# A change to a kernel

A Trainium2 kernel in raw Bass for eight cores. Each change is traced through the code before it is run; then its result is given, and at the end why.

## The inputs

From the reference program:

~~~python
kernel_name = 'mk_cond_resid_d2_seqx_r8_f7ff6c'
~~~

The reference program's inputs, by name, type and shape, before any split over the cores:

~~~text
x: float32 [128, 32, 512]
itok_B_78_3631: int32 [128]
itok_B_2_6: int32 [128]
L0_cond_log_dt: float32 [32]
L0_cond_C: float32 [32, 64, 2]
L0_cond_log_A_real: float32 [32, 64]
L0_cond_A_imag: float32 [32, 64]
L0_cond_D: float32 [32]
L1_cond_W_gate: float32 [1376, 512]
L1_cond_W_up: float32 [1376, 512]
L1_cond_W_down: float32 [512, 1376]
L1_cond_A_gate: float32 [1, 16, 16, 512]
L1_cond_B_gate: float32 [1, 16, 1376, 16]
L1_cond_A_up: float32 [1, 16, 16, 512]
L1_cond_B_up: float32 [1, 16, 1376, 16]
L1_cond_A_down: float32 [1, 16, 16, 1376]
L1_cond_B_down: float32 [1, 16, 512, 16]
~~~

## The kernel

This version passes the check below. Parts that the changes do not touch are left out, as marked.

~~~python
from contextlib import ExitStack
import concourse.bass as bass
from concourse import mybir
F32 = mybir.dt.float32
F16 = mybir.dt.float16
I32 = mybir.dt.int32
ALU = mybir.AluOpType
ACT = mybir.ActivationFunctionType
P = 128
CORES = 8
NB_ALL, NH, NL = 128, 32, 512
NB = NB_ALL // CORES
TOK = NB * NH
NST = 64
FF = 1376
R = 16
NAD = 16
KL = NL // P
FT = (FF + P - 1) // P
G4 = 4
NGRP = NB // G4
GT = G4 * NH
NPAIR = NB // 2
PT = 2 * NH
CA, CC = 16, 32
NE = CA + CC
CHUNK = 64
KZ = 2 * CHUNK + NL
STRIP = KZ - CHUNK
HG = 8
NHG = NH // HG
HQ = HG // 2
XCOL = KL * NB
S_K, S_X, S_W, S_T, S_ACT, S_T2 = 256.0, 8.0, 256.0, 4.0, 4.0, 2.0
G_SCALE = S_X * S_W
Y_SCALE = S_K * S_X
O_SCALE = S_ACT * S_W
assert S_T * S_W == 0.5 * G_SCALE and S_T2 * S_W == 0.5 * O_SCALE
TWO_PI = 6.283185307179586
PI_HI = 6.28125
PI_LO = TWO_PI - PI_HI
INV_HI = 0.15915493667125702
INV_LO = 1 / TWO_PI - INV_HI
TURN = 6.283185
# ... lines 45 to 47 left out
MAGIC = 12582912.0
EXP_C = [0.00139411, 0.00836917, 0.04166635, 0.16666505, 0.5, 1.0]
WP = 2 * KL * P
WD0 = 2 * KL * FF
NW = WD0 + FT * NL
PIECES = [(m * WP, min(WP, WD0 - m * WP)) for m in range(FT)]
PIECES += [(c, min(WP, NW - c)) for c in range(WD0, NW, WP)]
NRAW, NGU = 3, 4
EARLY = 5
SPLIT_AT = [[5], [6], [7], [8], [9], [10, 11], [12], [13], [14, 15], [16], []]
ORDER = list(range(EARLY)) + [i for s in SPLIT_AT for i in s]
assert sorted(ORDER) == list(range(len(PIECES))) and len(SPLIT_AT) == FT
C_PAR, C_D = 0, 5 * NH
C_LAG = C_D + NH
C_LPOS = C_LAG + NE
C_TMASK = C_LPOS + XCOL
C_HPI = C_TMASK + GT
C_BIAS2 = C_HPI + 1
C_SIGN = C_BIAS2 + 1
C_QUARTER = C_SIGN + 1
C_ONE = C_QUARTER + 1
C_ID = C_ONE + CA
N_SMALL = C_ID + P
NIDX = 2 + NGRP
N_INT = NB + 2 * NIDX
PASSES = ((0, 0), (1, 0), (0, 1))
NEARLY = 3
BANKS = ((0, 1), (2, 3), (6, 7), (5, 4))
WARM = 28
AHEAD = 8
DOWN_BANK = (4, 0, 1, 2, 3)
AD_BEFORE = (7, 8, 9)
AD_PARTS = ((0, 1), (2, 3), (4, 5), (6, 7), (8, 9), (10,))
def build(nc, small, ints, xr, xa, wall, a_tab, b_tab, ad_tab, bd_tab, out):
    ctx = ExitStack()
    with ctx:
        def sb(name, shape, dt):
            return ctx.enter_context(nc.sbuf_tensor(name, shape, dt))
        def sem(name):
            return ctx.enter_context(nc.semaphore(name))
        kd = nc.dram_tensor("kd", [NHG * 2, KZ * HG], F16, kind="Internal").ap()
# ... lines 89 to 100 left out
        stage = sb("stage", [P, 2 * 2 * 2 * FF], F16)
# ... lines 102 to 112 left out
        XR = NH * 4 * NB * 2
        xr_hl = early[:, 0:2 * XR].rearrange("p (e h n) -> p e h n", e=2, h=NH)
        xr_h, xr_l = xr_hl[:, 0], xr_hl[:, 1]
# ... lines 116 to 119 left out
        o1 = 2 * FT * TOK
        sg = early[:, o1:o1 + 4 * TOK].bitcast(F32).rearrange("p (s n) -> p s n", s=2)
        kd_zeros = tf[0:2 * NHG].rearrange("p q n -> p (q n)").bitcast(F16)[:, 0:(P - 1) * HG]
        xr_raw = stage[0:CHUNK, 0:2 * XR].bitcast(F32)
        b_dense = stage[:, :].rearrange("p (s e f) -> p s e f", s=2, e=2)
        ad_rows = stage[:, 0:4 * FF].bitcast(F32).rearrange("p (i n) -> p i n", i=2)
        bd_raw = stage[:, 4 * FF:4 * FF + 2 * NGRP * NL].bitcast(F32).rearrange("p (q n) -> p q n", q=NGRP)
# ... lines 127 to 133 left out
        kt = bp[:].rearrange("p j g f -> p (j g f)").bitcast(F32)
        kt0 = [0]
        A_RAW = 2 * 2 * NL
        def table(n):
            kt0[0] += HG * n
            assert kt0[0] <= NPAIR * FF - A_RAW
            return kt[:, kt0[0] - HG * n:kt0[0]].rearrange("p (h n) -> p h n", h=HG)
        theta, turns, sin_t, mag = [[table(NE) for _ in range(NHG)] for _ in range(4)]
        cos_t, g1, g2 = [[table(CA) for _ in range(NHG)] for _ in range(3)]
        fac2 = [table(CC) for _ in range(NHG)]
        a_rows = kt[:, NPAIR * FF - A_RAW:].rearrange("p (i n) -> p i n", i=2)
        FAC1, FAC2 = slice(0, CA), slice(CA, NE)
        c0 = [0]
        def col(n=NH):
            c0[0] += n
            assert c0[0] <= 62 * NH
            return chain[:, c0[0] - n:c0[0]]
# ... lines 151 to 154 left out
        lags = small_sb[:, C_LAG:C_LPOS]
# ... lines 156 to 164 left out
        eg_k, eg_r, eg_p, u3, eg_o, t_im = [col() for _ in range(6)]
        d_re, d_im, den, u1, u2, a_re2 = [col() for _ in range(6)]
# ... lines 167 to 172 left out
        def term(x4, o, i):
            return x4[:, (2 * o + i) * NH:(2 * o + i + 1) * NH]
        ps = ctx.enter_context(nc.psum_tensor("ps", [P, 8, 512], F32))
        K_BANK = (0, 1, 2, 3)
        Y_BANK = (6, 4, 6, 4)
        A_BANK = (4, 0)
        DOWN_AFTER = [max(m for m in range(FT) if DOWN_BANK[k] in BANKS[m % len(BANKS)]) for k in range(2)]
        T_BANK, T2_BANK = 4, 5
        HALVES = (slice(0, NHG // 2), slice(NHG // 2, NHG))
        T2_AFTER = max(m for m in range(FT) if T2_BANK in BANKS[m % len(BANKS)])
        s_par, s_small, s_gbd = [sem(n) for n in ("parameters_in", "small_in", "bd_in")]
        s_ga, s_gad = [[sem(f"{n}_in{i}") for i in range(2)] for n in ("a", "ad")]
        s_xa = [sem(f"x_in{g}") for g in range(NHG)]
        s_xr = [sem(f"xr_in{i}") for i in range(NHG)]
        s_w = [sem(f"w_in{i}") for i in range(NRAW)]
        s_gb = [sem(f"b_in{i}") for i in range(2)]
        s_idx, s_zero, s_issued = sem("idx_ready"), sem("zeros_ready"), sem("gather_issued")
        s_v, s_a = sem("vector_step"), sem("trig_ready")
        s_mag, s_exp = sem("decay_exponents_ready"), sem("decays_ready")
        s_theta, s_fac2 = sem("angles_ready"), sem("second_factors_ready")
        s_k, s_kh, s_kl = [sem(n) for n in ("kernels_summed", "kernel_high", "kernel_low")]
        s_kz = sem("kernel_zeros_stored")
        s_kw = [sem(f"kernel_stored{i}") for i in range(NHG)]
        s_strip = [sem(f"strips_in{i}") for i in range(NHG)]
        s_xrh, s_xrs, s_xrc = [sem(n) for n in ("xr_high", "xr_scaled", "xr_copied")]
        s_xrl, s_xrd = sem("xr_low"), sem("last_xr_low")
        s_y, s_ym, s_x1, s_xh, s_xl = [sem(n) for n in ("conv_done", "conv_masked", "x1_ready", "x1_high", "x1_low")]
        s_yl, s_ys = sem("conv_low_copied"), sem("conv_parts_summed")
        s_wh, s_wl = sem("w_high"), sem("w_low")
# ... lines 202 to 213 left out
        N_SMALL_DMA = 2
        B_PACKS = (3 * 4, 2 * 4)
        def fsize(m):
            return min(P, FF - m * P)
        def raw_view(i):
            n = PIECES[ORDER[i]][1]
            return wraw[:, i % NRAW, 0:n]
        def split_views(i):
            p = ORDER[i]
            c, n = PIECES[p]
            if p < FT:
                return wgu[:, p % NGU, 0, 0:n], wgu[:, p % NGU, 1, 0:n]
            return wd[:, 0, c - WD0:c - WD0 + n], wd[:, 1, c - WD0:c - WD0 + n]
        def split_count(piece):
            return ORDER.index(piece) + 1
        def conv_sums(g, e):
            banks = ps[:, Y_BANK[g]:Y_BANK[g] + 2, :].rearrange("p j (n e b) -> p (j n) e b", e=2, b=NB)
            return banks[:, :, e]
        def turned_a(i, half):
            return ps[:, A_BANK[i] + half, :].rearrange("p (k n) -> p k n", k=2)
        def a_part(e, i, half):
            return a_hl[:, e, 2 * half:2 * half + 2, 2 * i:2 * i + 2].rearrange("p k q g b r -> p k (q g b r)")
        def late_pair(blk, jq):
            return (blk * 4 + jq + 1) * 2 * FF > 2 * (NPAIR * FF - A_RAW)
        def group_x1(g):
            return x1[:, g].rearrange("p j k h b -> p (j k h b)")
        def group_xs(g, e):
            return xs[:, e, g].rearrange("p j k h b -> p (j k h b)")
        def tokens(x):
            return x.rearrange("p (h b) -> p h b", b=NB)
        def adapters(x, q):
            return tokens(x)[:, :, q * G4:(q + 1) * G4]
        def by_quads(x):
            return x.rearrange("p (g n) -> p g n", n=HQ * NB)
        def pair_t(t, ph):
            return t.rearrange("p (q f) (h b) -> p q f h b", f=2, b=2)[:, :, ph]
        def pair_cols(t, ph):
            return t.rearrange("p q (h b) -> p q h b", b=G4)[:, :, :, 2 * ph:2 * ph + 2]
        def ad_round(i):
            return range(4 * i, min(4 * i + 4, FT))
        def ad_bank(m):
            return BANKS[(AD_BEFORE[m // 4] + 2) % len(BANKS)][m % 4 // 2]
        def turned_ad(ms):
            n = len(ms) * P * 2
            return ps[0:fsize(ms[0]), ad_bank(ms[0]), 0:n].rearrange("p (q n) -> p q n", n=G4 * R)
        def ad_part(e, ms):
            return ad_hl[0:fsize(ms[0]), ms[0]:ms[-1] + 1, :, e].rearrange("p m q b r -> p (m q) (b r)")
        def kernel_store(eng, i):
            dst = bass.AP(kd.tensor, (i * 2 * KZ + P - 1) * HG, [[CC * HG, CA], [KZ * HG, 2], [1, CC * HG]])
            eng.dma_start(dst, khl[:, i].rearrange("a e c h -> a e (c h)")).then_inc(s_kw[i], 16)
        def strip_load(eng, g, e):
            src = bass.AP(kd.tensor, (g * 2 + e) * KZ * HG, [[HG, CHUNK], [1, STRIP * HG]])
            eng.dma_start(strips[g][e * CHUNK:(e + 1) * CHUNK].rearrange("p n h -> p (n h)"),
                          src).then_inc(s_strip[g], 16)
        block = ctx.enter_context(nc.Block())
        V = {}
        @block.vector
        def _(dve):
            v = nc.vector
            at = V
            def op(name, ins):
                at[name] = len(at) + 1
                ins.then_inc(s_v, 1)
            def after(name):
                dve.wait_ge(s_v, at[name])
            def bc(x, m):
                return x.unsqueeze(2).to_broadcast([x.shape[0], x.shape[1], m])
# ... lines 281 to 294 left out
            def fill():
                if between:
                    name, emit = between.pop(0)
                    if name == "c00":
                        dve.wait_ge(s_small, 16 * N_SMALL_DMA)
                    if name in needs:
                        after(needs[name])
                    op(name, emit())
# ... lines 303 to 343 left out
            def decay_step():
                name, before, emit = decay.pop(0)
                after(before)
                op(name, emit())
# ... lines 348 to 362 left out
            after("m5")
            op("t_im", stt(t_im, u2, INV_LO, t_im, ALU.mult, ALU.add))
            decay_step()
            def turn(i):
                dve.wait_ge(s_theta, i + 1)
                op(f"round_a{i}", ts(turns[i][:, :, FAC1], theta[i][:, :, FAC1], MAGIC, None, ALU.add))
                op(f"round_b{i}", ts(turns[i][:, :, FAC2], theta[i][:, :, FAC2], quarter, MAGIC, ALU.add, ALU.add))
            def fraction(i):
                after(f"round_b{i}")
                op(f"turn{i}", stt(theta[i], turns[i], MAGIC, theta[i], ALU.subtract, ALU.subtract))
            def size(i):
                after(f"turn{i}")
                op(f"size{i}", stt(turns[i][:, :, FAC1], theta[i][:, :, FAC1], -1.0, theta[i][:, :, FAC1],
                                   ALU.mult, ALU.max))
            after("t_im")
            op("s1", ts(u1, t_im, MAGIC, None, ALU.add))
            decay_step()
            after("s1")
            op("th1", stt(th1, u1, MAGIC, t_im, ALU.subtract, ALU.subtract))
            decay_step()
            after("th1")
# ... lines 384 to 393 left out
            decay_step()
            size(0)
            decay_step()
            after("a2")
            op("minus_a_re", ts(term(a4, 1, 1), are, -1.0, None, ALU.mult))
            op("den", v.reciprocal(den, u3))
            after("den")
            op("a4", tt(a4.rearrange("p (o n) -> p o n", o=4), a4.rearrange("p (o n) -> p o n", o=4),
                        den.unsqueeze(1).to_broadcast([P, 4, NH]), ALU.mult))
            assert not decay and not between
            dve.wait_ge(s_a, 2)
            after("g_exp")
            after("a4")
# ... lines 407 to 410 left out
            def two_sums(name, o, x4, x2):
                op(name + "_m", tt(m4.rearrange("p (o n) -> p o n", o=2), x4.rearrange("p (o n) -> p o n", o=2),
                                   x2.unsqueeze(1).to_broadcast([P, 2, 2 * NH]), ALU.mult))
                m = m4.rearrange("p (o i n) -> p o i n", o=2, i=2)
                after(name + "_m")
                op(name, tt(o.rearrange("p (o n) -> p o n", o=2), m[:, :, 0], m[:, :, 1], ALU.add))
# ... lines 417 to 420 left out
            def factors(i):
                hs = slice(i * HG, (i + 1) * HG)
                dve.wait_ge(s_a, 2 + 3 * (i + 1))
                after("pq")
                op(f"g1{i}", tt(g1[i], bc(coef_p[:, hs], CA), cos_t[i], ALU.mult))
                op(f"g2{i}", tt(g2[i], bc(coef_q[:, hs], CA), sin_t[i][:, :, FAC1], ALU.mult))
                dve.wait_ge(s_exp, i + 1)
                after(f"g2{i}")
                op(f"g12{i}", tt(g1[i], g1[i], g2[i], ALU.add))
                after(f"g12{i}")
                op(f"factors{i}", tt(g1[i], g1[i], mag[i][:, :, FAC1], ALU.mult))
            def kernel_low(i):
                dve.wait_ge(s_kh, i + 1)
                hi, lo = [khl[:, i, e].rearrange("a c h -> a (c h)") for e in range(2)]
                v.scalar_tensor_tensor(lo, ps[0:CA, K_BANK[i], 0:HG * CC], S_K, hi, ALU.mult,
                                       ALU.subtract).then_inc(s_kl, 1)
            def phases(i):
                turn(i)
                fraction(i)
                size(i)
            def xr_copy(q):
                if q < NHG - 1:
                    dve.wait_ge(s_xrl, q + 1)
                else:
                    dve.wait_ge(s_xrd, 1)
                heads = slice(q * HG, (q + 1) * HG)
                v.tensor_copy(xr_hl[CHUNK:P, :, heads].rearrange("p e h n -> p e (h n)"),
                              xr_hl[0:CHUNK, :, heads].rearrange("p e h n -> p e (h n)")).then_inc(s_xrc, 1)
            def xr_low(q):
                dve.wait_ge(s_xrh, q + 1)
                heads = slice(q * HG, (q + 1) * HG)
                v.scalar_tensor_tensor(xr_l[0:CHUNK, heads].rearrange("p h n -> p (h n)"),
                                       xr_raw[:, q * XR // NHG:(q + 1) * XR // NHG], S_X,
                                       xr_h[0:CHUNK, heads].rearrange("p h n -> p (h n)"),
                                       ALU.mult, ALU.subtract).then_inc(s_xrd, 1)
            factors(0)
            phases(1)
            kernel_low(0)
            phases(2)
            xr_copy(0)
            factors(1)
            phases(3)
            kernel_low(1)
            factors(2)
            factors(3)
            kernel_low(2)
            xr_copy(1)
            def w_low(i):
                hi, lo = split_views(i)
                dve.wait_ge(s_wh, i + 1)
                v.scalar_tensor_tensor(lo, raw_view(i), S_W, hi, ALU.mult, ALU.subtract).then_inc(s_wl, 1)
            def b_low(i, half):
                cols = slice(half * FF, (half + 1) * FF)
                dve.wait_ge(s_bh, i + 1)
                v.scalar_tensor_tensor(b_dense[:, i, 1, cols], b_raw[i][:, cols], S_W, b_dense[:, i, 0, cols],
                                       ALU.mult, ALU.subtract).then_inc(s_bl, 1)
            def pair_b_low(jq):
                dve.wait_ge(s_bl, 4)
                if late_pair(1, jq):
                    dve.wait_ge(s_at, 2)
                v.tensor_copy(bp[64:96, 4 + jq].rearrange("p g f -> p (g f)"),
                              b_dense[32 * jq:32 * jq + 32, 1, 1, :]).then_inc(s_pkl, 1)
            def a_low(i):
                for half in range(2):
                    dve.wait_ge(s_ah, 2 * i + half + 1)
                    v.scalar_tensor_tensor(a_part(1, i, half), turned_a(i, half), S_W, a_part(0, i, half), ALU.mult,
                                           ALU.subtract).then_inc(s_al, 1)
            def conv_add(g):
                ym = tf[:].rearrange("p q n -> p (q n)")
                ym_j = ym.rearrange("p (j k h b) -> p j k h b", j=2, k=KL, h=HQ)
                mask_h = mask[:].unsqueeze(2).to_broadcast([P, KL, HQ, NB])
                dve.wait_ge(s_y, g + 1)
                if g:
                    dve.wait_ge(s_x1, g)
                dve.wait_ge(s_yl, g + 1)
                v.scalar_tensor_tensor(ym.rearrange("p (n b) -> p n b", b=NB), conv_sums(g, 0), 1 / Y_SCALE, y_low,
                                       ALU.mult, ALU.add).then_inc(s_ys, 1)
                dve.wait_ge(s_ys, g + 1)
                for j in range(2):
                    last = v.tensor_tensor(ym_j[:, j], ym_j[:, j], mask_h, ALU.mult)
                last.then_inc(s_ym, 1)
                dve.wait_ge(s_ym, g + 1)
                dve.wait_ge(s_xa[g], 16)
                v.tensor_tensor(group_x1(g), group_x1(g), ym, ALU.add).then_inc(s_x1, 1)
            def x1_low(g):
                dve.wait_ge(s_xh, g + 1)
                v.scalar_tensor_tensor(group_xs(g, 1), group_x1(g), S_X, group_xs(g, 0), ALU.mult,
                                       ALU.subtract).then_inc(s_xl, 1)
            w_low(0)
            kernel_low(3)
            xr_low(3)
            a_low(0)
            conv_add(0)
            xr_copy(2)
            a_low(1)
            x1_low(0)
            w_low(1)
            conv_add(1)
            xr_copy(3)
            x1_low(1)
            b_low(0, 0)
            conv_add(2)
            b_low(0, 1)
            x1_low(2)
# ... lines 525 to 530 left out
            for jq in range(2):
                pair_b_low(jq)
            def masked(bank, scale, ready, done):
                dve.wait_ge(ready, 1)
                v.scalar_tensor_tensor(tf[:], ps[:, bank, :].rearrange("p (q n) -> p q n", q=NGRP), scale,
                                       tmask.unsqueeze(1).to_broadcast([P, NGRP, GT]), ALU.mult,
                                       ALU.mult).then_inc(done, 1)
# ... lines 538 to 540 left out
            def t_rows(r0, t):
                for i in range(4):
                    g, ph = i // 2, i % 2
                    v.tensor_copy(pair_t(tm[r0:r0 + 32, g], ph), pair_cols(t[32 * i:32 * i + 32], ph)).then_inc(s_tm, 1)
            v.tensor_tensor(tl[:], tf[:], th[:], ALU.subtract).then_inc(s_tl, 1)
            t_rows(64, th)
            dve.wait_ge(s_tl, 1)
# ... lines 548 to 550 left out
            def ad_low(i):
                dve.wait_ge(s_adh, i + 1)
                v.scalar_tensor_tensor(ad_part(1, AD_PARTS[i]), turned_ad(AD_PARTS[i]), S_W, ad_part(0, AD_PARTS[i]),
                                       ALU.mult, ALU.subtract).then_inc(s_adl, 1)
            def bd_low():
                dve.wait_ge(s_bdh, 1)
                v.scalar_tensor_tensor(bd_hl[:, 1], bd_raw, S_W, bd_hl[:, 0], ALU.mult, ALU.subtract).then_inc(s_bdl, 1)
            done = EARLY
            for m in range(FT):
# ... lines 560 to 566 left out
                dve.wait_ge(s_acth, m + 1)
                v.tensor_tensor(act[rows, m, 1], af[rows, m % 2], act[rows, m, 0], ALU.subtract).then_inc(s_actl, 1)
                if m in AD_BEFORE:
                    for i in range(2):
# ... lines 571 to 577 left out
            dve.wait_ge(s_t2h, 1)
            v.tensor_tensor(tl[:], tf[:], th[:], ALU.subtract).then_inc(s_t2l, 1)
            def result(k, groups, bank):
                cols = slice(groups.start * HG * NB, groups.stop * HG * NB)
                v.scalar_tensor_tensor(by_quads(out_sb[:, k * TOK:(k + 1) * TOK][:, cols]), by_quads(ps[:, bank, cols]),
                                       1 / O_SCALE, x1_k[:, 2 * groups.start:2 * groups.stop, k], ALU.mult,
                                       ALU.add).then_inc(s_o, 1)
# ... lines 585 to 591 left out
        def _(act_e):
            s = nc.scalar
            def xr_high(q):
                raw = xr_raw[:, q * XR // NHG:(q + 1) * XR // NHG]
                act_e.wait_ge(s_xr[q], 16)
                s.activation(xr_h[0:CHUNK, q * HG:(q + 1) * HG].rearrange("p h n -> p (h n)"), raw, ACT.Copy,
                             scale=S_X).then_inc(s_xrh, 1)
            def xr_scaled(q):
                raw = xr_raw[:, q * XR // NHG:(q + 1) * XR // NHG]
                act_e.wait_ge(s_xrh, q + 1)
                s.activation(raw, raw, ACT.Copy, scale=S_X).then_inc(s_xrs, 1)
            def w_high(i):
                hi, _ = split_views(i)
                p = ORDER[i]
                act_e.wait_ge(s_w[i % NRAW], 16 * (i // NRAW + 1))
                if NGU <= p < FT:
                    act_e.wait_ge(s_wu, p - NGU + 1)
                if p == FT:
                    act_e.wait_ge(s_bl, 4)
                s.activation(hi, raw_view(i), ACT.Copy, scale=S_W).then_inc(s_wh, 1)
            def sines(i):
                act_e.wait_ge(s_v, V[f"turn{i}"])
                s.activation(sin_t[i][:, :, FAC1], theta[i][:, :, FAC1], ACT.Sin, scale=-TURN).then_inc(s_a, 1)
                s.activation(sin_t[i][:, :, FAC2], theta[i][:, :, FAC2], ACT.Sin, bias=bias2,
                             scale=-TURN).then_inc(s_a, 1)
                act_e.wait_ge(s_v, V[f"size{i}"])
                s.activation(cos_t[i], turns[i][:, :, FAC1], ACT.Sin, bias=half_pi, scale=-TURN).then_inc(s_a, 1)
            def decays(i):
                act_e.wait_ge(s_mag, i + 1)
                s.activation(mag[i], mag[i], ACT.Exp).then_inc(s_exp, 1)
            def kernel_high(i):
                act_e.wait_ge(s_k, i + 1)
                s.activation(khl[:, i, 0].rearrange("a c h -> a (c h)"), ps[0:CA, K_BANK[i], 0:HG * CC], ACT.Copy,
                             scale=S_K).then_inc(s_kh, 1)
            act_e.wait_ge(s_zero, 1)
            s.activation(warm[:, 0:1], zrow[0:NH, 0:1], ACT.Sin)
            xr_high(0)
            xr_scaled(0)
            xr_high(1)
            act_e.wait_ge(s_v, V["turn_step"])
            s.activation(sin1, th1, ACT.Sin, scale=-TURN).then_inc(s_a, 1)
            s.activation(cos1, ab1, ACT.Sin, bias=half_pi, scale=-TURN).then_inc(s_a, 1)
            sines(0)
            for i in range(NHG):
                decays(i)
            s.activation(warm[:, 1:2], zrow[0:NH, 0:1], ACT.Sin)
            kernel_high(0)
            xr_scaled(1)
            sines(1)
            xr_high(2)
            sines(2)
            kernel_high(1)
            sines(3)
            act_e.wait_ge(s_kl, 2)
            kernel_store(s, 1)
            xr_high(3)
            xr_scaled(2)
            kernel_high(2)
            w_high(0)
            act_e.wait_ge(s_kl, 3)
            kernel_store(s, 2)
            kernel_high(3)
            w_high(1)
            act_e.wait_ge(s_kl, 4)
            kernel_store(s, 3)
            def b_high(i):
                act_e.wait_ge(s_gb[i], 16)
                s.activation(b_dense[:, i, 0], b_raw[i], ACT.Copy, scale=S_W).then_inc(s_bh, 1)
            def a_high(i):
                act_e.wait_ge(s_at, i + 1)
                for half in range(2):
                    s.activation(a_part(0, i, half), turned_a(i, half), ACT.Copy, scale=S_W).then_inc(s_ah, 1)
            def conv_low(g):
                act_e.wait_ge(s_y, g + 1)
                if g:
                    act_e.wait_ge(s_ys, g)
                s.activation(y_low, conv_sums(g, 1), ACT.Copy, scale=1 / Y_SCALE).then_inc(s_yl, 1)
            def x1_high(g):
                act_e.wait_ge(s_x1, g + 1)
                s.activation(group_xs(g, 0), group_x1(g), ACT.Copy, scale=S_X).then_inc(s_xh, 1)
            conv_low(0)
            for i in range(2):
                a_high(i)
            x1_high(0)
            act_e.wait_ge(s_xrl, NHG - 1)
            conv_low(1)
            act_e.wait_ge(s_xrd, 1)
            b_high(0)
            x1_high(1)
            b_high(1)
            conv_low(2)
            x1_high(2)
# ... lines 684 to 688 left out
            act_e.wait_ge(s_tf, 1)
            s.activation(th[:], tf[:], ACT.Copy).then_inc(s_th, 1)
            act_e.wait_ge(s_th, 1)
            for i in range(4):
                g, ph = i // 2, i % 2
                s.activation(pair_t(tm[0:32, g], ph), pair_cols(th[32 * i:32 * i + 32], ph),
                             ACT.Copy).then_inc(s_tm, 1)
            done = EARLY
            for m in range(FT):
# ... lines 698 to 701 left out
                s.activation(sg[rows, m % 2], ps[rows, BANKS[m % len(BANKS)][0], :], ACT.Silu,
                             scale=1 / G_SCALE).then_inc(s_sg, 1)
                act_e.wait_ge(s_af, m + 1)
                s.activation(act[rows, m, 0], af[rows, m % 2], ACT.Copy).then_inc(s_acth, 1)
                if m in AD_BEFORE:
                    i = AD_BEFORE.index(m)
                    act_e.wait_ge(s_adt, i + 1)
                    for part in AD_PARTS[2 * i:2 * i + 2]:
                        s.activation(ad_part(0, part), turned_ad(part), ACT.Copy, scale=S_W).then_inc(s_adh, 1)
                for _ in SPLIT_AT[m]:
                    w_high(done)
                    done += 1
                if m == 8:
                    act_e.wait_ge(s_gbd, 16 * NGRP)
                    act_e.wait_ge(s_ta, 1)
                    s.activation(bd_hl[:, 0], bd_raw, ACT.Copy, scale=S_W).then_inc(s_bdh, 1)
            act_e.wait_ge(s_t2f, 1)
            s.activation(th[:], tf[:], ACT.Copy).then_inc(s_t2h, 1)
        @block.tensor
        def _(pe):
            mm = nc.tensor.matmul
            def kernel_sum(i):
                pe.wait_ge(s_v, V[f"factors{i}"])
                pe.wait_ge(s_fac2, i + 1)
                for h in range(HG):
                    mm(ps[0:CA, K_BANK[i], h:HG * CC:HG], g1[i][:, h, :], fac2[i][:, h, :],
                       start=(h == 0), stop=False, skip_group_check=True)
                mm(ps[0:CA, K_BANK[i], 0:HG], onehot, d_row[:, i * HG:(i + 1) * HG],
                   start=False, stop=True, skip_group_check=True).then_inc(s_k, 1)
            def warm_up(n):
                for _ in range(n):
                    mm(ps[:, T2_BANK, 0:P], zrow[:], zrow[:], start=True, stop=True)
            kernel_sum(0)
            warm_up(WARM)
            def conv(g, heads=range(HG)):
                pe.wait_ge(s_xrc, g + 1)
                if g == 1:
                    pe.wait_ge(s_al, 2)
                if g >= 2:
                    pe.wait_ge(s_x1, g - 1)
                pe.wait_ge(s_strip[g], 32)
                for hh in heads:
                    h = g * HG + hh
                    for o in range(-1, 2 * KL - 1):
                        k0 = (o + 1) // 2
                        par = o % 2
                        ncol = NB * (KL - k0)
                        t = strips[g][:, CHUNK * (o + 1):CHUNK * (o + 1) + P, hh]
                        xc = slice(par * XCOL, par * XCOL + ncol)
                        first, final = o == -1, o == 2 * KL - 2
                        y = ps[:, Y_BANK[g] + hh // HQ, :].rearrange("p (k h e b) -> p k h e b", k=KL, h=HQ, e=2)
                        last = mm(y[:, k0:, hh % HQ], t, xr_hl[:, :, h, xc].rearrange("p e (k b) -> p k e b", b=NB),
                                  start=first, stop=final, skip_group_check=True)
                if hh == HG - 1:
                    last.then_inc(s_y, 1)
# ... lines 757 to 786 left out
            def pairs_ready(blk):
                pe.wait_ge(s_pk[blk], 16 * B_PACKS[blk])
                if blk:
                    pe.wait_ge(s_pkl, 4)
            def lora_up(m, pairs=range(NPAIR)):
                f = fsize(m)
                for g in range(2):
                    for j in pairs:
                        o = tokens(ps[0:f, BANKS[m % len(BANKS)][g], :])[:, :, 2 * j:2 * j + 2]
                        last = mm(o, bp[0:96, j, g, m * P:m * P + f],
                                  tm[0:96, g, j].rearrange("p (h b) -> p h b", b=2), start=False, stop=(j == NPAIR - 1), skip_group_check=(m < NEARLY))
                if NPAIR - 1 in pairs:
                    last.then_inc(s_gu, 1)
# ... lines 800 to 849 left out
            def turn_ad(i):
                pe.wait_ge(s_af, AD_BEFORE[i] - 1)
                if i == 0:
                    for j in range(2):
                        pe.wait_ge(s_gad[j], 16)
                for m in ad_round(i):
                    for j in range(2):
                        at = (m % 2 * 2 + j) * P
                        last = mm(ps[0:fsize(m), ad_bank(m), at:at + P], ad_rows[:, j, m * P:m * P + fsize(m)], eye,
                                  start=(m % 2 == 0 and j == 0), stop=(j == 1 and (m % 2 == 1 or m == FT - 1)),
                                  skip_group_check=True)
                last.then_inc(s_adt, 1)
# ... lines 862 to 868 left out
            def lora_down_in(m):
                kf = fsize(m)
                for q in range(NGRP):
                    cols = slice(q * GT, (q + 1) * GT)
                    for e in range(2):
                        last = mm(ps[:, T2_BANK, cols].rearrange("p (h b) -> p h b", b=G4), ad_hl[0:kf, m, q].rearrange("p e b r -> p (e b r)"),
                                  adapters(act[0:kf, m, e], q), start=(m == 0 and q == 0 and e == 0),
                                  stop=(m == FT - 1 and q == NGRP - 1 and e == 1), skip_group_check=True)
                if m == FT - 1:
                    last.then_inc(s_t2, 1)
            def down(k, m, groups=slice(0, NHG), bank=None):
                kf = fsize(m)
                w = slice(m * NL + k * P, m * NL + (k + 1) * P)
                cols = slice(groups.start * HG * NB, groups.stop * HG * NB)
                for we, ae in PASSES:
                    mm(ps[:, bank or DOWN_BANK[k], cols], wd[0:kf, we, w], act[0:kf, m, ae, cols],
                       start=(m == 0 and we == 0 and ae == 0), stop=False)
            def lora_down_out(k, groups=slice(0, NHG), bank=None):
                heads = slice(groups.start * HG, groups.stop * HG)
                for q in range(NGRP):
                    o = adapters(ps[:, bank or DOWN_BANK[k], :], q)[:, heads]
                    for be, t in ((0, th), (0, tl), (1, th)):
                        last = mm(o, bd_hl[:, be, q, k * P:(k + 1) * P],
                                  t[:, q].rearrange("p (h b) -> p h b", b=G4)[:, heads], start=False,
                                  stop=(be == 1 and q == NGRP - 1))
                last.then_inc(s_d, 1)
# ... lines 895 to 922 left out
        def _(sp):
            sp.dma_start(small_sb[:, C_PAR:C_D], small[:, C_PAR:C_D]).then_inc(s_par, 16)
            sp.dma_start(small_sb[:, C_D:], small[:, C_D:]).then_inc(s_small, 16)
            sp.dma_start(ints_sb[:], ints).then_inc(s_small, 16)
            def w_load(i):
                c, n = PIECES[ORDER[i]]
                if i >= NRAW:
                    sp.wait_ge(s_wl, i - NRAW + 1)
                sp.dma_start(raw_view(i), wall[:, c:c + n]).then_inc(s_w[i % NRAW], 16)
            for q in range(NHG):
                n = XR // NHG
                sp.dma_start(xr_raw[:, q * n:(q + 1) * n], xr[:, q * n:(q + 1) * n]).then_inc(s_xr[q], 16)
            sp.wait_ge(s_zero, 2)
            sp.dma_start(kd[:, 0:(P - 1) * HG], kd_zeros).then_inc(s_kz, 16)
            w_load(0)
            def x_load(g):
                n = HG * XCOL
                sp.dma_start(group_x1(g), xa[:, g * n:(g + 1) * n]).then_inc(s_xa[g], 16)
            for g in range(2):
                x_load(g)
            sp.wait_ge(s_kl, 1)
            kernel_store(sp, 0)
            w_load(1)
            sp.wait_ge(s_kz, 16)
            for i in range(NHG - 1):
                sp.wait_ge(s_kw[i], 16)
                strip_load(sp, i, 0)
                strip_load(sp, i, 1)
            x_load(2)
            sp.wait_ge(s_kw[NHG - 1], 16)
            sp.wait_ge(s_y, 1)
            for e in range(2):
                strip_load(sp, NHG - 1, e)
            w_load(2)
            x_load(3)
            def pair_b(blk, jq, copies):
                if late_pair(blk, jq):
                    sp.wait_ge(s_at, 2)
                rows = slice(32 * jq, 32 * jq + 32)
                for r0, e in copies:
                    sp.dma_start(bp[r0:r0 + 32, blk * 4 + jq].rearrange("p g f -> p (g f)"),
                                 b_dense[rows, blk, e, :]).then_inc(s_pk[blk], 16)
# ... lines 965 to 978 left out
            for k in range(KL - 1):
                sp.wait_ge(s_o, k + 1)
                sp.dma_start(out[k], out_sb[:, k * TOK:(k + 1) * TOK]).then_inc(s_out, 16)
            for i, groups in enumerate(HALVES):
                cols = slice(groups.start * HG * NB, groups.stop * HG * NB)
                sp.wait_ge(s_o, KL + i)
                sp.dma_start(out[KL - 1, :, cols],
                             out_sb[:, (KL - 1) * TOK:KL * TOK][:, cols]).then_inc(s_out, 16)
            sp.wait_ge(s_out, 16 * (KL + 1))
        @block.gpsimd
        def _(pool):
            g = nc.gpsimd
            g.memset(zrow[:], 0.0).then_inc(s_zero, 1)
            g.memset(kd_zeros, 0.0).then_inc(s_zero, 1)
            pool.wait_ge(s_small, 16 * N_SMALL_DMA)
            adp, base = ints_sb[:, NB:NB + NIDX], ints_sb[:, NB + NIDX:]
            g.tensor_scalar(idx[:], adp, float(R), None, ALU.mult).then_inc(s_idx, 1)
            pool.wait_ge(s_idx, 1)
            g.tensor_tensor(idx[:], idx[:], base, ALU.add).then_inc(s_idx, 1)
            pool.wait_ge(s_idx, 2)
            gathers = [0]
            def gather(dst, tab, j, s):
                gathers[0] += 1
                g.indirect_dma_start(out=dst, out_offset=None, in_=tab,
                                     in_offset=bass.IndirectOffsetOnAxis(ap=idx[:, j:j + 1], axis=0),
                                     engine_sem=s_issued).then_inc(s, 16)
            def gathers_issued():
                pool.wait_ge(s_issued, gathers[0])
            for i in range(2):
                gather(b_raw[i], b_tab, i, s_gb[i])
            gathers_issued()
            def exponents(i):
                g.tensor_tensor(mag[i], d_re[:, i * HG:(i + 1) * HG].unsqueeze(2).to_broadcast([P, HG, NE]),
                                lags.unsqueeze(1).to_broadcast([P, HG, NE]), ALU.mult).then_inc(s_mag, 1)
            def angles(i):
                g.tensor_tensor(theta[i], t_im[:, i * HG:(i + 1) * HG].unsqueeze(2).to_broadcast([P, HG, NE]),
                                lags.unsqueeze(1).to_broadcast([P, HG, NE]), ALU.mult).then_inc(s_theta, 1)
            pool.wait_ge(s_v, V["t_im"])
            angles(0)
            for i in range(NHG):
                exponents(i)
            angles(1)
            for i in range(2):
                gather(a_rows[:, i], a_tab, i, s_ga[i])
            def second_factor(i):
                gathers_issued()
                pool.wait_ge(s_exp, i + 1)
                pool.wait_ge(s_a, 2 + 3 * i + 2)
                g.tensor_tensor(fac2[i], mag[i][:, :, FAC2], sin_t[i][:, :, FAC2], ALU.mult).then_inc(s_fac2, 1)
            def xr_low(q):
                raw = xr_raw[:, q * XR // NHG:(q + 1) * XR // NHG]
                gathers_issued()
                pool.wait_ge(s_xrs, q + 1)
                g.tensor_tensor(xr_l[0:CHUNK, q * HG:(q + 1) * HG].rearrange("p h n -> p (h n)"), raw,
                                xr_h[0:CHUNK, q * HG:(q + 1) * HG].rearrange("p h n -> p (h n)"),
                                ALU.subtract).then_inc(s_xrl, 1)
            second_factor(0)
            angles(2)
            angles(3)
            xr_low(0)
            second_factor(1)
            xr_low(1)
            second_factor(2)
            second_factor(3)
            xr_low(2)
            for i in range(2):
                pool.wait_ge(s_pk[i], 16 * B_PACKS[i])
            pool.wait_ge(s_pkl, 4)
            for i in range(2):
                gather(ad_rows[:, i], ad_tab, i, s_gad[i])
# ... lines 1049 to 1051 left out
def kernel(x, itok_B_78_3631, itok_B_2_6, L0_cond_log_dt, L0_cond_C, L0_cond_log_A_real, L0_cond_A_imag, L0_cond_D,
# ... lines 1053 to 1057 left out
    def arr(a):
        return np.asarray(a)
# ... lines 1060 to 1067 left out
    a_tab = np.concatenate([arr(a)[0].reshape(NAD * R, NL) for a in (L1_cond_A_gate, L1_cond_A_up)], axis=1)
# ... lines 1069 to 1099 left out
        xr = xb.reshape(NB, NH, KL, 2, CHUNK)[..., ::-1].transpose(4, 1, 3, 2, 0).reshape(CHUNK, -1)
# ... lines 1101 to 1105 left out
    aps = {k: nc.dram_tensor(k, v.shape, mybir.dt.from_np(v.dtype), kind="ExternalInput").ap()
           for k, v in in_maps[0].items()}
    y = nc.dram_tensor("y", (KL, P, TOK), F32, kind="ExternalOutput").ap()
# ... lines 1109 to 1112 left out
~~~

## The check

Each version is built for the chip and then run in the instruction-level simulator with its race detector on. The run must end, and the outputs must be finite and agree with the reference within bounds. A version can fail by a data race, a semaphore race, a deadlock, NaN or inf, wrong values, a read of memory that it has not written, or a refusal by the build. The simulator fills memory that was never written with NaN and refuses most reads of bytes that still belong to an earlier tile.

## Change 1, to the kernel above

~~~diff
--- before.py
+++ after.py
@@ -120,7 +120,7 @@
         o1 = 2 * FT * TOK
         sg = early[:, o1:o1 + 4 * TOK].bitcast(F32).rearrange("p (s n) -> p s n", s=2)
         kd_zeros = tf[0:2 * NHG].rearrange("p q n -> p (q n)").bitcast(F16)[:, 0:(P - 1) * HG]
-        xr_raw = stage[0:CHUNK, 0:2 * XR].bitcast(F32)
+        xr_raw = stage[:, 0:2 * XR].bitcast(F32)
         b_dense = stage[:, :].rearrange("p (s e f) -> p s e f", s=2, e=2)
         ad_rows = stage[:, 0:4 * FF].bitcast(F32).rearrange("p (i n) -> p i n", i=2)
         bd_raw = stage[:, 4 * FF:4 * FF + 2 * NGRP * NL].bitcast(F32).rearrange("p (q n) -> p q n", q=NGRP)
@@ -139,6 +139,7 @@
             assert kt0[0] <= NPAIR * FF - A_RAW
             return kt[:, kt0[0] - HG * n:kt0[0]].rearrange("p (h n) -> p h n", h=HG)
         theta, turns, sin_t, mag = [[table(NE) for _ in range(NHG)] for _ in range(4)]
+        mag_all = kt[:, kt0[0] - NH * NE:kt0[0]].rearrange("p (h n) -> p h n", h=NH)
         cos_t, g1, g2 = [[table(CA) for _ in range(NHG)] for _ in range(3)]
         fac2 = [table(CC) for _ in range(NHG)]
         a_rows = kt[:, NPAIR * FF - A_RAW:].rearrange("p (i n) -> p i n", i=2)
@@ -188,14 +189,12 @@
         s_gb = [sem(f"b_in{i}") for i in range(2)]
         s_idx, s_zero, s_issued = sem("idx_ready"), sem("zeros_ready"), sem("gather_issued")
         s_v, s_a = sem("vector_step"), sem("trig_ready")
-        s_mag, s_exp = sem("decay_exponents_ready"), sem("decays_ready")
-        s_theta, s_fac2 = sem("angles_ready"), sem("second_factors_ready")
+        s_exp = sem("decays_ready")
         s_k, s_kh, s_kl = [sem(n) for n in ("kernels_summed", "kernel_high", "kernel_low")]
         s_kz = sem("kernel_zeros_stored")
         s_kw = [sem(f"kernel_stored{i}") for i in range(NHG)]
         s_strip = [sem(f"strips_in{i}") for i in range(NHG)]
-        s_xrh, s_xrs, s_xrc = [sem(n) for n in ("xr_high", "xr_scaled", "xr_copied")]
-        s_xrl, s_xrd = sem("xr_low"), sem("last_xr_low")
+        s_xrh, s_xrl = sem("xr_high"), sem("xr_low")
         s_y, s_ym, s_x1, s_xh, s_xl = [sem(n) for n in ("conv_done", "conv_masked", "x1_ready", "x1_high", "x1_low")]
         s_yl, s_ys = sem("conv_low_copied"), sem("conv_parts_summed")
         s_wh, s_wl = sem("w_high"), sem("w_low")
@@ -363,8 +362,12 @@
             after("m5")
             op("t_im", stt(t_im, u2, INV_LO, t_im, ALU.mult, ALU.add))
             decay_step()
+            def angles(i):
+                after("t_im")
+                op(f"angles{i}", tt(theta[i], bc(t_im[:, i * HG:(i + 1) * HG], NE),
+                                    lags.unsqueeze(1).to_broadcast([P, HG, NE]), ALU.mult))
             def turn(i):
-                dve.wait_ge(s_theta, i + 1)
+                after(f"angles{i}")
                 op(f"round_a{i}", ts(turns[i][:, :, FAC1], theta[i][:, :, FAC1], MAGIC, None, ALU.add))
                 op(f"round_b{i}", ts(turns[i][:, :, FAC2], theta[i][:, :, FAC2], quarter, MAGIC, ALU.add, ALU.add))
             def fraction(i):
@@ -377,6 +380,7 @@
             after("t_im")
             op("s1", ts(u1, t_im, MAGIC, None, ALU.add))
             decay_step()
+            angles(0)
             after("s1")
             op("th1", stt(th1, u1, MAGIC, t_im, ALU.subtract, ALU.subtract))
             decay_step()
@@ -394,6 +398,7 @@
             decay_step()
             size(0)
             decay_step()
+            op("exponents", tt(mag_all, bc(d_re, NE), lags.unsqueeze(1).to_broadcast([P, NH, NE]), ALU.mult))
             after("a2")
             op("minus_a_re", ts(term(a4, 1, 1), are, -1.0, None, ALU.mult))
             op("den", v.reciprocal(den, u3))
@@ -427,6 +432,7 @@
                 dve.wait_ge(s_exp, i + 1)
                 after(f"g2{i}")
                 op(f"g12{i}", tt(g1[i], g1[i], g2[i], ALU.add))
+                op(f"second_factors{i}", tt(fac2[i], mag[i][:, :, FAC2], sin_t[i][:, :, FAC2], ALU.mult))
                 after(f"g12{i}")
                 op(f"factors{i}", tt(g1[i], g1[i], mag[i][:, :, FAC1], ALU.mult))
             def kernel_low(i):
@@ -435,36 +441,29 @@
                 v.scalar_tensor_tensor(lo, ps[0:CA, K_BANK[i], 0:HG * CC], S_K, hi, ALU.mult,
                                        ALU.subtract).then_inc(s_kl, 1)
             def phases(i):
+                angles(i)
                 turn(i)
                 fraction(i)
                 size(i)
-            def xr_copy(q):
-                if q < NHG - 1:
-                    dve.wait_ge(s_xrl, q + 1)
-                else:
-                    dve.wait_ge(s_xrd, 1)
-                heads = slice(q * HG, (q + 1) * HG)
-                v.tensor_copy(xr_hl[CHUNK:P, :, heads].rearrange("p e h n -> p e (h n)"),
-                              xr_hl[0:CHUNK, :, heads].rearrange("p e h n -> p e (h n)")).then_inc(s_xrc, 1)
             def xr_low(q):
                 dve.wait_ge(s_xrh, q + 1)
                 heads = slice(q * HG, (q + 1) * HG)
-                v.scalar_tensor_tensor(xr_l[0:CHUNK, heads].rearrange("p h n -> p (h n)"),
+                v.scalar_tensor_tensor(xr_l[:, heads].rearrange("p h n -> p (h n)"),
                                        xr_raw[:, q * XR // NHG:(q + 1) * XR // NHG], S_X,
-                                       xr_h[0:CHUNK, heads].rearrange("p h n -> p (h n)"),
-                                       ALU.mult, ALU.subtract).then_inc(s_xrd, 1)
+                                       xr_h[:, heads].rearrange("p h n -> p (h n)"),
+                                       ALU.mult, ALU.subtract).then_inc(s_xrl, 1)
             factors(0)
             phases(1)
             kernel_low(0)
             phases(2)
-            xr_copy(0)
+            xr_low(0)
             factors(1)
             phases(3)
             kernel_low(1)
             factors(2)
+            xr_low(1)
+            kernel_low(2)
             factors(3)
-            kernel_low(2)
-            xr_copy(1)
             def w_low(i):
                 hi, lo = split_views(i)
                 dve.wait_ge(s_wh, i + 1)
@@ -508,16 +507,15 @@
                                        ALU.subtract).then_inc(s_xl, 1)
             w_low(0)
             kernel_low(3)
-            xr_low(3)
             a_low(0)
             conv_add(0)
-            xr_copy(2)
             a_low(1)
             x1_low(0)
+            xr_low(2)
             w_low(1)
             conv_add(1)
-            xr_copy(3)
             x1_low(1)
+            xr_low(3)
             b_low(0, 0)
             conv_add(2)
             b_low(0, 1)
@@ -594,12 +592,8 @@
             def xr_high(q):
                 raw = xr_raw[:, q * XR // NHG:(q + 1) * XR // NHG]
                 act_e.wait_ge(s_xr[q], 16)
-                s.activation(xr_h[0:CHUNK, q * HG:(q + 1) * HG].rearrange("p h n -> p (h n)"), raw, ACT.Copy,
+                s.activation(xr_h[:, q * HG:(q + 1) * HG].rearrange("p h n -> p (h n)"), raw, ACT.Copy,
                              scale=S_X).then_inc(s_xrh, 1)
-            def xr_scaled(q):
-                raw = xr_raw[:, q * XR // NHG:(q + 1) * XR // NHG]
-                act_e.wait_ge(s_xrh, q + 1)
-                s.activation(raw, raw, ACT.Copy, scale=S_X).then_inc(s_xrs, 1)
             def w_high(i):
                 hi, _ = split_views(i)
                 p = ORDER[i]
@@ -617,7 +611,7 @@
                 act_e.wait_ge(s_v, V[f"size{i}"])
                 s.activation(cos_t[i], turns[i][:, :, FAC1], ACT.Sin, bias=half_pi, scale=-TURN).then_inc(s_a, 1)
             def decays(i):
-                act_e.wait_ge(s_mag, i + 1)
+                act_e.wait_ge(s_v, V["exponents"])
                 s.activation(mag[i], mag[i], ACT.Exp).then_inc(s_exp, 1)
             def kernel_high(i):
                 act_e.wait_ge(s_k, i + 1)
@@ -626,8 +620,6 @@
             act_e.wait_ge(s_zero, 1)
             s.activation(warm[:, 0:1], zrow[0:NH, 0:1], ACT.Sin)
             xr_high(0)
-            xr_scaled(0)
-            xr_high(1)
             act_e.wait_ge(s_v, V["turn_step"])
             s.activation(sin1, th1, ACT.Sin, scale=-TURN).then_inc(s_a, 1)
             s.activation(cos1, ab1, ACT.Sin, bias=half_pi, scale=-TURN).then_inc(s_a, 1)
@@ -635,25 +627,24 @@
             for i in range(NHG):
                 decays(i)
             s.activation(warm[:, 1:2], zrow[0:NH, 0:1], ACT.Sin)
+            xr_high(1)
+            sines(1)
             kernel_high(0)
-            xr_scaled(1)
-            sines(1)
-            xr_high(2)
             sines(2)
             kernel_high(1)
             sines(3)
             act_e.wait_ge(s_kl, 2)
             kernel_store(s, 1)
-            xr_high(3)
-            xr_scaled(2)
+            w_high(0)
             kernel_high(2)
-            w_high(0)
+            xr_high(2)
             act_e.wait_ge(s_kl, 3)
             kernel_store(s, 2)
             kernel_high(3)
-            w_high(1)
+            xr_high(3)
             act_e.wait_ge(s_kl, 4)
             kernel_store(s, 3)
+            w_high(1)
             def b_high(i):
                 act_e.wait_ge(s_gb[i], 16)
                 s.activation(b_dense[:, i, 0], b_raw[i], ACT.Copy, scale=S_W).then_inc(s_bh, 1)
@@ -673,9 +664,8 @@
             for i in range(2):
                 a_high(i)
             x1_high(0)
-            act_e.wait_ge(s_xrl, NHG - 1)
             conv_low(1)
-            act_e.wait_ge(s_xrd, 1)
+            act_e.wait_ge(s_xrl, NHG)
             b_high(0)
             x1_high(1)
             b_high(1)
@@ -722,7 +712,6 @@
             mm = nc.tensor.matmul
             def kernel_sum(i):
                 pe.wait_ge(s_v, V[f"factors{i}"])
-                pe.wait_ge(s_fac2, i + 1)
                 for h in range(HG):
                     mm(ps[0:CA, K_BANK[i], h:HG * CC:HG], g1[i][:, h, :], fac2[i][:, h, :],
                        start=(h == 0), stop=False, skip_group_check=True)
@@ -734,7 +723,7 @@
             kernel_sum(0)
             warm_up(WARM)
             def conv(g, heads=range(HG)):
-                pe.wait_ge(s_xrc, g + 1)
+                pe.wait_ge(s_xrl, g + 1)
                 if g == 1:
                     pe.wait_ge(s_al, 2)
                 if g >= 2:
@@ -931,7 +920,8 @@
                 sp.dma_start(raw_view(i), wall[:, c:c + n]).then_inc(s_w[i % NRAW], 16)
             for q in range(NHG):
                 n = XR // NHG
-                sp.dma_start(xr_raw[:, q * n:(q + 1) * n], xr[:, q * n:(q + 1) * n]).then_inc(s_xr[q], 16)
+                src = bass.AP(xr.tensor, q * n, [[0, 2], [XR, CHUNK], [1, n]])
+                sp.dma_start(xr_raw[:, q * n:(q + 1) * n], src).then_inc(s_xr[q], 16)
             sp.wait_ge(s_zero, 2)
             sp.dma_start(kd[:, 0:(P - 1) * HG], kd_zeros).then_inc(s_kz, 16)
             w_load(0)
@@ -1005,42 +995,12 @@
             def gathers_issued():
                 pool.wait_ge(s_issued, gathers[0])
             for i in range(2):
+                gather(a_rows[:, i], a_tab, i, s_ga[i])
+            gathers_issued()
+            pool.wait_ge(s_strip[0], 32)
+            for i in range(2):
                 gather(b_raw[i], b_tab, i, s_gb[i])
             gathers_issued()
-            def exponents(i):
-                g.tensor_tensor(mag[i], d_re[:, i * HG:(i + 1) * HG].unsqueeze(2).to_broadcast([P, HG, NE]),
-                                lags.unsqueeze(1).to_broadcast([P, HG, NE]), ALU.mult).then_inc(s_mag, 1)
-            def angles(i):
-                g.tensor_tensor(theta[i], t_im[:, i * HG:(i + 1) * HG].unsqueeze(2).to_broadcast([P, HG, NE]),
-                                lags.unsqueeze(1).to_broadcast([P, HG, NE]), ALU.mult).then_inc(s_theta, 1)
-            pool.wait_ge(s_v, V["t_im"])
-            angles(0)
-            for i in range(NHG):
-                exponents(i)
-            angles(1)
-            for i in range(2):
-                gather(a_rows[:, i], a_tab, i, s_ga[i])
-            def second_factor(i):
-                gathers_issued()
-                pool.wait_ge(s_exp, i + 1)
-                pool.wait_ge(s_a, 2 + 3 * i + 2)
-                g.tensor_tensor(fac2[i], mag[i][:, :, FAC2], sin_t[i][:, :, FAC2], ALU.mult).then_inc(s_fac2, 1)
-            def xr_low(q):
-                raw = xr_raw[:, q * XR // NHG:(q + 1) * XR // NHG]
-                gathers_issued()
-                pool.wait_ge(s_xrs, q + 1)
-                g.tensor_tensor(xr_l[0:CHUNK, q * HG:(q + 1) * HG].rearrange("p h n -> p (h n)"), raw,
-                                xr_h[0:CHUNK, q * HG:(q + 1) * HG].rearrange("p h n -> p (h n)"),
-                                ALU.subtract).then_inc(s_xrl, 1)
-            second_factor(0)
-            angles(2)
-            angles(3)
-            xr_low(0)
-            second_factor(1)
-            xr_low(1)
-            second_factor(2)
-            second_factor(3)
-            xr_low(2)
             for i in range(2):
                 pool.wait_ge(s_pk[i], 16 * B_PACKS[i])
             pool.wait_ge(s_pkl, 4)
~~~

### Trace

1. The diff, hunk by hunk.
- `xr_raw` grows from partitions 0–63 of `stage` to all 128.
- `mag_all` is a new view of `kt`.
- `s_mag`, `s_theta`, `s_fac2`, `s_xrs`, `s_xrc` and `s_xrd` go; `s_exp`, `s_xrh` and `s_xrl` stay.
- VectorE gains `angles`, `exponents` and `second_factors`, and `xr_low` on 128 partitions counted in `s_xrl`; `xr_copy` goes.
- The VectorE order of `xr_low`, `kernel_low(2)` and `factors(3)` moves; `xr_low(2)` and `xr_low(3)` land among the `conv_add` calls.
- ScalarE: `xr_high` covers 128 partitions, `xr_scaled` goes, `decays` waits on `V["exponents"]`, and the calls are reordered. The wait before `b_high(0)` becomes `s_xrl >= NHG`.
- TensorE: the `s_fac2` wait goes; `conv` waits on `s_xrl`.
- SP: the xr load reads its source twice through a step of 0.
- Pool: gathers of a come first, then a wait on `s_strip[0]`, then gathers of b; all its tensor work goes.

2. `mag_all`. Each `table(NE)` takes HG * NE = 8 * 48 = 384 columns. `mag` is the last of four groups of four tables, so it is the last 1536 columns before `kt0[0]`. NH * NE = 32 * 48 = 1536, and `mag_all` is taken before `cos_t` is allocated. The `mag[i]` equal heads 8i to 8i+7 of `mag_all`, so the names agree.

3. Inputs of `exponents` and `angles`. Pool formerly read `d_re` behind only `pool.wait_ge(s_v, V["t_im"])`. VectorE now runs `after("t_im")` before both, which covers the same writer of `d_re`. Is `lags` loaded on VectorE's side? `fill` waits on `s_small` at "c00", but the calls to `fill` are left out, so its place before `angles(0)` is not visible. This stays open, weakly.

4. `second_factors{i}`. It reads `mag[i]` after `dve.wait_ge(s_exp, i + 1)` and `sin_t[i]` after `s_a >= 2 + 3 * (i + 1)`: 5, 8, 11, 14. ScalarE gives 2 for `sin1` and `cos1`, then 3 per `sines`. TensorE waits on `V["factors{i}"]`, a later op on the same counter, and VectorE is strict FIFO, so `fac2` is covered.

5. The xr load. XR = 32 * 4 * 16 * 2 = 4096 fp32 per row, n = 1024. The source `[[0, 2], [XR, CHUNK], [1, n]]` names 2 * 64 * 1024 elements, the destination 128 * 1024. A source may repeat, by the DMA page of the Trainium skill ("DMA: Bandwidth & Descriptors"); the destination steps partitions only in dim 0. Both halves of the partitions get the same rows, as `xr_copy` used to arrange. `xr_low` reads one quadrant start (0) for both inputs.

6. Pool. Does the wait on `s_strip[0] >= 32` close a cycle? SP gives it after `s_kl >= 1`, `s_kz` and `s_kw[0]`. None of these needs the gather of b. `s_kz` needs `s_zero >= 2`, met by Pool's first two instructions. No cycle there. The first a gather goes to `a_rows`, which the assert keeps apart from the tables.

7. First phase of the two engines. ScalarE runs `sines(0)`, `decays` (needs `exponents`, emitted before VectorE waits for `s_a >= 2`), `xr_high(1)`, `sines(1)`, `kernel_high(0)`, `sines(2)`, `kernel_high(1)`, `sines(3)`. VectorE runs `factors(0)`, `phases(1)`, `kernel_low(0)`, `phases(2)`, `xr_low(0)` with `s_xrh >= 1`, `factors(1)`, `phases(3)`, `kernel_low(1)`, `factors(2)`, `xr_low(1)` with `s_xrh >= 2`. Each wait has its producer earlier. `kernel_low(2)` needs `kernel_high(2)`, which needs `s_kl >= 2`, `w_high(0)` and `kernel_sum(2)`; met. `kernel_high(3)` needs `s_kl >= 3` and `factors(3)`; met. The order of `kernel_sum` calls on TensorE is left out.

8. Second phase. VectorE now emits: `w_low(0)`, `kernel_low(3)`, `a_low(0)`, `conv_add(0)`, `a_low(1)`, `x1_low(0)`, `xr_low(2)`, `w_low(1)`, `conv_add(1)`, `x1_low(1)`, `xr_low(3)`, `b_low(0, 0)`. ScalarE emits: `xr_high(3)`, store, `w_high(1)`, `conv_low(0)`, `a_high(0)`, `a_high(1)`, `x1_high(0)`, `conv_low(1)`, `act_e.wait_ge(s_xrl, NHG)`, `b_high(0)`, `x1_high(1)`.

9. Values at the first trips. `x1_low(0)` waits on `s_xh >= 1`, given by `x1_high(0)`. `xr_low(2)` waits on `s_xrh >= 3`, given before `kernel_store(s, 2)`; `s_xrl` becomes 3. `conv_add(1)` waits on `s_yl >= 2`, given by `conv_low(1)`, which sits before the new wait. So `conv_add(1)` can finish and `s_x1` reaches 2.

10. Next, VectorE reaches `x1_low(1)`: `dve.wait_ge(s_xh, g + 1)` with g = 1 asks for 2. Who gives the second increment? Only `x1_high(1)`, through `.then_inc(s_xh, 1)`. On ScalarE it stands behind `act_e.wait_ge(s_xrl, NHG)`, which asks for 4.

11. Who brings `s_xrl` to 4? The increments are those of VectorE's `xr_low(0..3)`, since Pool's `xr_low` is removed. `xr_low(3)` is emitted after `x1_low(1)`. VectorE waits for `s_xh` = 2 with `s_xrl` at 3, and ScalarE waits for `s_xrl` = 4 with `s_xh` at 1. In the version before, ScalarE's `s_xrd` wait was fed by `xr_low(3)` ahead of `a_low(0)`; that order is gone.

12. Could another path break the cycle? `wait_ge` is executed by each sequencer in program order, so neither engine passes its wait. No DMA increments `s_xrl` or `s_xh`. The left-out ScalarE lines 684 to 688 follow `x1_high(2)`, and VectorE's 525 to 530 follow `x1_low(2)`, so both are behind the blocked waits. The cycle holds on every schedule.

13. Remaining places. `conv(3)` on TensorE asks for `s_xrl >= 4`, a count that does not come. `b_dense` over `xr_raw` is guarded by the very wait that blocks, so no overwrite of `stage` happens first.

14. Weighing. The open point of step 3 is only possible; the cycle between `x1_low(1)` and `act_e.wait_ge(s_xrl, NHG)` is certain. The forecast is a deadlock of VectorE and ScalarE after `conv_add(1)`, with TensorE, SP and Pool stopping behind them.

Verdict before the run: it deadlocks (chance of passing: 3 in 100).

### Result

The version deadlocked.

~~~text
DeadlockException: Deadlock detected!
simulate(): machine quiescent with 43 timeline(s) still parked — deadlock:
  core 0 I-1012: parked on SemWait { wait: SyncWait { sync_type: semaphore, id: 144, ant_name: Some("x1_low"), wait_mode: sem_ge_imm, wait_value: Some(2), wait_reg: None }, receive_overhead_ns: 29 }
  core 0 I-1029: parked on DeviceAcq
~~~

## Trying a fix

Steps 10 and 11 found this cycle. The parked wait for "x1_low" = 2, likely TensorE's, lacks x1_low(1). Moving xr_low(3) ahead of x1_low(1), into the old place of xr_copy(3), supplies s_xrl = 4 and keeps ScalarE's guard of stage.

~~~diff
--- before.py
+++ after.py
@@ -515,6 +515,6 @@
             w_low(1)
             conv_add(1)
+            xr_low(3)
             x1_low(1)
-            xr_low(3)
             b_low(0, 0)
             conv_add(2)
~~~

After conv_add(1), xr_low(3) needs only s_xrh = 4, which xr_high(3) gives before conv_low(0). ScalarE then passes its wait for NHG, reaches x1_high(1), and frees x1_low(1). conv(3) also gets its count. The remaining risk is a fault that the deadlock hid: the late gathers of b, whose target b_raw is in left-out lines, or the wider use of stage. The printed waits cover these, so a pass is likelier. Chance of passing: 85 in 100.

The patched version passed the check.

The run confirms that this move alone removes the deadlock; no other fault showed in the check, and the patched version was not run on a chip. It cures the fault and keeps the whole change, giving up only `x1_low(1)` ahead of `xr_low(3)`. By the code, `x1_high(1)` ahead of ScalarE's wait would also open the cycle (not run). That the waits cover `b_raw`, and that TensorE was the parked waiter, were guesses at left-out lines.

## Why change 1 failed

The rule comes from the code: each engine meets its `wait_ge` calls in program order, so an increment placed behind a wait cannot come until that wait is met. Before the change, ScalarE's `s_xrl` wait for three was fed by Pool's own queue, and its `s_xrd` wait by an early `xr_low(3)`.

A chip would hang too (not run): the hang page of the Trainium skill lists unsatisfiable semaphore waits as a cause.

The trace in hindsight. Steps 9 to 12 decided it, and their counts hold.

Step 3 is false in a detail: "Pool formerly read `d_re` behind only `pool.wait_ge(s_v, V["t_im"])`". Pool had also passed `pool.wait_ge(s_small, 16 * N_SMALL_DMA)`, that is 32, and the `s_idx` waits. The `s_small` wait is what covered `lags`. Step 1 overstates in "all its tensor work goes": Pool keeps its two memsets and the `tensor_scalar` and `tensor_tensor` that form `idx`; its exponents, angles, second factors and `xr_low` go.

Step 3's doubt about `lags` rests on left-out `fill` calls. The patched version keeps those reads and passed, so the check found no fault there. Step 7 leaves the order of the `kernel_sum` calls open, and step 13 places `conv(3)` without its printed call.

To carry over. When a change moves an increment, within its queue or to another one, or moves or retargets a wait, list what stands ahead of the increment in its queue and what stands behind the wait in its own. Check that nothing ahead of the increment needs, directly or through a third queue, something issued behind the wait. Here `xr_low(3)` stayed on VectorE's queue and only moved later in it.
